# Re-timed set-up calendar for the first chunk's projections and the FFN weight preparation, with the startup gathers reordered

A Trainium2 kernel in raw Bass, reviewed for correctness before it was run.

## The reference

~~~python
import numpy as np
import jax
import jax.numpy as jnp
def _softmax(x, axis=-1):
    return jax.nn.softmax(x, axis=axis)
def _gelu(x):
    return jax.nn.gelu(x, approximate=True)
def _silu(x):
    return jax.nn.silu(x)
def _sigmoid(x):
    return jax.nn.sigmoid(x)
def _layernorm(x, axis=-1, eps=1e-05):
    m = jnp.mean(x, axis=axis, keepdims=True)
    v = jnp.var(x, axis=axis, keepdims=True)
    return (x - m) / jnp.sqrt(v + eps)
def _scatter_add(tgt, idx, src, axis=0):
    return tgt.at[idx].add(src)
def _segment_sum(src, seg, n):
    return jax.ops.segment_sum(src, seg, n)
kernel_name = 'mk_lm_tower_d1_tok_ids1024_r4_026ec1'
def setup_inputs(seed: int=0):
    np.random.seed(seed)
    _w = jnp.asarray
    def _rec_inputs():
        import jax
        import jax.numpy as jnp
        _rk = jax.random.key(seed)
        x = jax.random.randint(jax.random.fold_in(_rk, 1), (2, 1024), 0, 12564, jnp.int32)
        return x
    x = _rec_inputs()
    def _L0_tok_setup():
        import jax, jax.numpy as jnp
        import numpy as np
        VOCAB, DIM, N_DOM, EXP = (50257, 256, 8, 32)
        B, S = (4, 1024)
        key = jax.random.key(seed)
        k1, k2, k3, k4, k5, k6 = jax.random.split(key, 6)
        token_ids = jax.random.randint(k1, (B, S), 0, VOCAB, dtype=jnp.int32)
        dom = jax.random.randint(k2, (VOCAB,), 0, N_DOM, dtype=jnp.int32)
        routed = jax.random.uniform(k3, (VOCAB,)) < 0.2
        domain_map = jnp.where(routed, dom, jnp.int32(-1))
        emb_table = jax.random.normal(k4, (VOCAB, DIM), dtype=jnp.float32) * 0.02
        lim_e = 0.1 * np.sqrt(6.0 / (DIM + EXP))
        lim_p = 0.1 * np.sqrt(6.0 / (EXP + DIM))
        W_exp = jax.random.uniform(k5, (N_DOM, EXP, DIM), minval=-lim_e, maxval=lim_e, dtype=jnp.float32)
        W_proj = jax.random.uniform(k6, (N_DOM, DIM, EXP), minval=-lim_p, maxval=lim_p, dtype=jnp.float32)
        return {'token_ids': token_ids, 'domain_map': domain_map, 'emb_table': emb_table, 'W_exp': W_exp, 'W_proj': W_proj}
    _L0_tok_all = _L0_tok_setup()
    _L0_tok_in = {k: v for k, v in _L0_tok_all.items() if k in ('domain_map', 'emb_table', 'W_exp', 'W_proj')}
    del _L0_tok_all
    def _L0_attn_setup():
        import jax, jax.numpy as jnp
        import numpy as np
        import math
        B, L, D, H = (4, 1024, 256, 16)
        d = D // H
        def _stp_forward(x, Wqkv_w, Wqkv_b, out_w, out_b, W_static, Lambda_raw, Gamma):
            b, l, dm = x.shape
            scale = 1.0 / math.sqrt(d)
            qkv = x @ Wqkv_w.T + Wqkv_b
            qkv = qkv.reshape(b, l, 3, H, d)
            qkv = jnp.transpose(qkv, (2, 0, 3, 1, 4))
            q, k, v = (qkv[0], qkv[1], qkv[2])
            k = k * scale
            retention = 1.0 - jax.nn.sigmoid(Lambda_raw)
            qs = jnp.moveaxis(q, 2, 0)
            ks_ = jnp.moveaxis(k, 2, 0)
            vs = jnp.moveaxis(v, 2, 0)
            def step(state, qkv_t):
                q_t, k_t, v_t = qkv_t
                hebbian = jnp.einsum('bhi,bhj->bhij', v_t, k_t)
                state = retention[None] * state + Gamma[None] * hebbian
                y_t = jnp.einsum('bhij,bhj->bhi', W_static[None] + state, q_t)
                return (state, y_t)
            state0 = jnp.zeros((b, H, d, d), dtype=x.dtype)
            _, ys = jax.lax.scan(step, state0, (qs, ks_, vs))
            y = jnp.transpose(ys, (1, 0, 2, 3)).reshape(b, l, dm)
            return y @ out_w.T + out_b
        key = jax.random.key(seed)
        ks = jax.random.split(key, 8)
        s = 0.02
        x = jax.random.normal(ks[0], (B, L, D), dtype=jnp.float32)
        Wqkv_w = jax.random.normal(ks[1], (3 * D, D), dtype=jnp.float32) * s
        Wqkv_b = jnp.zeros((3 * D,), dtype=jnp.float32)
        out_w = jax.random.normal(ks[2], (D, D), dtype=jnp.float32) * s
        out_b = jnp.zeros((D,), dtype=jnp.float32)
        W_static = jax.random.normal(ks[3], (H, d, d), dtype=jnp.float32) * s
        Lambda_raw = jax.random.uniform(ks[4], (H, d, d), dtype=jnp.float32, minval=-3.0, maxval=3.0)
        g = 0.5 / math.sqrt(d)
        Gamma = jax.random.uniform(ks[5], (H, d, d), dtype=jnp.float32, minval=-g, maxval=g)
        return {'x': x, 'Wqkv_w': Wqkv_w, 'Wqkv_b': Wqkv_b, 'out_w': out_w, 'out_b': out_b, 'W_static': W_static, 'Lambda_raw': Lambda_raw, 'Gamma': Gamma}
    _L0_attn_all = _L0_attn_setup()
    _L0_attn_in = {k: v for k, v in _L0_attn_all.items() if k in ('Wqkv_w', 'Wqkv_b', 'out_w', 'out_b', 'W_static', 'Lambda_raw', 'Gamma')}
    del _L0_attn_all
    def _L0_ffn_setup():
        import jax, jax.numpy as jnp
        import numpy as np
        QMAX = 127.0
        EPS = 1e-08
        def _quantize_per_token(x):
            amax = jnp.clip(jnp.max(jnp.abs(x), axis=-1, keepdims=True), EPS, None)
            scale = amax / QMAX
            x_q = jnp.clip(jnp.round(x / scale), -128, 127)
            return (x_q, scale)
        def _quantize_per_channel(w):
            amax = jnp.clip(jnp.max(jnp.abs(w), axis=-1, keepdims=True), EPS, None)
            scale = amax / QMAX
            w_q = jnp.clip(jnp.round(w / scale), -128, 127)
            return (w_q, scale)
        key = jax.random.key(seed)
        k1, k2, k3 = jax.random.split(key, 3)
        B, S, DIN, DOUT = (8, 1024, 256, 256)
        x = jax.random.normal(k1, (B, S, DIN), dtype=jnp.float32)
        weight = jax.random.normal(k2, (DOUT, DIN), dtype=jnp.float32) * 0.02
        bias = jax.random.normal(k3, (DOUT,), dtype=jnp.float32)
        return {'x': x, 'weight': weight, 'bias': bias}
    _L0_ffn_all = _L0_ffn_setup()
    _L0_ffn_in = {k: v for k, v in _L0_ffn_all.items() if k in ('weight', 'bias')}
    del _L0_ffn_all
    return {'x': x, 'L0_tok_domain_map': _L0_tok_in['domain_map'], 'L0_tok_emb_table': _L0_tok_in['emb_table'], 'L0_tok_W_exp': _L0_tok_in['W_exp'], 'L0_tok_W_proj': _L0_tok_in['W_proj'], 'L0_attn_Wqkv_w': _L0_attn_in['Wqkv_w'], 'L0_attn_Wqkv_b': _L0_attn_in['Wqkv_b'], 'L0_attn_out_w': _L0_attn_in['out_w'], 'L0_attn_out_b': _L0_attn_in['out_b'], 'L0_attn_W_static': _L0_attn_in['W_static'], 'L0_attn_Lambda_raw': _L0_attn_in['Lambda_raw'], 'L0_attn_Gamma': _L0_attn_in['Gamma'], 'L0_ffn_weight': _L0_ffn_in['weight'], 'L0_ffn_bias': _L0_ffn_in['bias']}
def reference(x, L0_tok_domain_map, L0_tok_emb_table, L0_tok_W_exp, L0_tok_W_proj, L0_attn_Wqkv_w, L0_attn_Wqkv_b, L0_attn_out_w, L0_attn_out_b, L0_attn_W_static, L0_attn_Lambda_raw, L0_attn_Gamma, L0_ffn_weight, L0_ffn_bias):
    import jax
    import jax.numpy as jnp
    def _L0_tok_ref(token_ids, domain_map, emb_table, W_exp, W_proj):
        import jax, jax.numpy as jnp
        import numpy as np
        VOCAB, DIM, N_DOM, EXP = (50257, 256, 8, 32)
        B, S = (4, 1024)
        base = emb_table[token_ids]
        dom = domain_map[token_ids]
        out = base
        n_domains = W_exp.shape[0]
        for d in range(n_domains):
            mask = (dom == d)[..., None].astype(base.dtype)
            expanded = jnp.einsum('bsd,ed->bse', base, W_exp[d])
            corr = jnp.einsum('bse,de->bsd', expanded, W_proj[d])
            out = out + 0.1 * corr * mask
        return out
    def _L0_attn_ref(x, Wqkv_w, Wqkv_b, out_w, out_b, W_static, Lambda_raw, Gamma):
        import jax, jax.numpy as jnp
        import numpy as np
        import math
        B, L, D, H = (4, 1024, 256, 16)
        d = D // H
        def _stp_forward(x, Wqkv_w, Wqkv_b, out_w, out_b, W_static, Lambda_raw, Gamma):
            b, l, dm = x.shape
            scale = 1.0 / math.sqrt(d)
            qkv = x @ Wqkv_w.T + Wqkv_b
            qkv = qkv.reshape(b, l, 3, H, d)
            qkv = jnp.transpose(qkv, (2, 0, 3, 1, 4))
            q, k, v = (qkv[0], qkv[1], qkv[2])
            k = k * scale
            retention = 1.0 - jax.nn.sigmoid(Lambda_raw)
            qs = jnp.moveaxis(q, 2, 0)
            ks_ = jnp.moveaxis(k, 2, 0)
            vs = jnp.moveaxis(v, 2, 0)
            def step(state, qkv_t):
                q_t, k_t, v_t = qkv_t
                hebbian = jnp.einsum('bhi,bhj->bhij', v_t, k_t)
                state = retention[None] * state + Gamma[None] * hebbian
                y_t = jnp.einsum('bhij,bhj->bhi', W_static[None] + state, q_t)
                return (state, y_t)
            state0 = jnp.zeros((b, H, d, d), dtype=x.dtype)
            _, ys = jax.lax.scan(step, state0, (qs, ks_, vs))
            y = jnp.transpose(ys, (1, 0, 2, 3)).reshape(b, l, dm)
            return y @ out_w.T + out_b
        return _stp_forward(x, Wqkv_w, Wqkv_b, out_w, out_b, W_static, Lambda_raw, Gamma)
    def _L0_ffn_ref(x, weight, bias):
        import jax, jax.numpy as jnp
        import numpy as np
        QMAX = 127.0
        EPS = 1e-08
        def _quantize_per_token(x):
            amax = jnp.clip(jnp.max(jnp.abs(x), axis=-1, keepdims=True), EPS, None)
            scale = amax / QMAX
            x_q = jnp.clip(jnp.round(x / scale), -128, 127)
            return (x_q, scale)
        def _quantize_per_channel(w):
            amax = jnp.clip(jnp.max(jnp.abs(w), axis=-1, keepdims=True), EPS, None)
            scale = amax / QMAX
            w_q = jnp.clip(jnp.round(w / scale), -128, 127)
            return (w_q, scale)
        B, S, DIN = x.shape
        w_q, w_scale = _quantize_per_channel(weight.astype(jnp.float32))
        x_flat = x.reshape(-1, DIN).astype(jnp.float32)
        x_q, x_scale = _quantize_per_token(x_flat)
        out = jnp.matmul(x_q, w_q.T) * x_scale * w_scale.T
        out = out.reshape(B, S, -1) + bias
        return out.astype(x.dtype)
    h = _L0_tok_ref(x, L0_tok_domain_map, L0_tok_emb_table, L0_tok_W_exp, L0_tok_W_proj)
    h = h + _L0_attn_ref(_layernorm(h, axis=-1), L0_attn_Wqkv_w, L0_attn_Wqkv_b, L0_attn_out_w, L0_attn_out_b, L0_attn_W_static, L0_attn_Lambda_raw, L0_attn_Gamma)
    h = h + _L0_ffn_ref(_layernorm(h, axis=-1), L0_ffn_weight, L0_ffn_bias)
    return h
_drawn_inputs = setup_inputs
def setup_inputs(seed=0):
    import zlib
    import numpy as np
    out = dict(_drawn_inputs(seed))
    spreads = {'L0_attn_Wqkv_b': (0.0, 0.8), 'L0_attn_out_b': (0.0, 2.0)}
    factors = {'L0_tok_W_exp': 56.125,
     'L0_tok_W_proj': 57.013,
     'L0_attn_Lambda_raw': 8.0,
     'L0_attn_Gamma': 8.0,
     'L0_attn_W_static': 64.0,
     'L0_ffn_weight': 5.826}
    for name, (base, spread) in spreads.items():
        noise = np.random.default_rng([zlib.crc32(name.encode()), seed]).standard_normal(out[name].shape)
        drawn = base * np.exp(spread * noise) if base else spread * noise
        out[name] = jnp.asarray(drawn.astype(out[name].dtype))
    for name, factor in factors.items():
        out[name] = (out[name] * factor).astype(out[name].dtype)
    return out
~~~

## The kernel before

This version passed the check below.

Parts that the change does not touch are left out, as marked.

~~~python
from contextlib import ExitStack
import numpy as np
import concourse.bass as bass
from concourse import mybir
from concourse.alu_op_type import AluOpType as ALU
F32 = mybir.dt.float32
BF16 = mybir.dt.bfloat16
I32 = mybir.dt.int32
ACT = mybir.ActivationFunctionType
AX = mybir.AxisListType
P = 128
BATCH, SEQ, DIM, HEADS, HD = 2, 1024, 256, 16, 16
TOKENS = BATCH * SEQ
NTILE = TOKENS // P
T = 512
TT = T // P
NC = TOKENS // T
KD = DIM // P
HG = HEADS * HD // P
UNITS = HG * HD
NB = 4
NA = HD // NB
PARTS = 3
NDOM, EXP = 8, 32
ROUND = 12582912.0
QMAX, QEPS, LNEPS = 127.0, 1e-8, 1e-5
WAKE = 10
LAG = 8
LEAD = 4
NVR, NVG, NU, NZ = 2, 8, 8, 16
FRONT, BACK, OWN = 1, -1, 0
PE_PLAN = [(0, OWN, "q", 1), (5, BACK, "attn", 0), (5.5, BACK, "attn", 1), (7, FRONT, "base_t", 0),
           (7.5, FRONT, "base_t", 1), (8.5, FRONT, "expand", 0), (9.2, FRONT, "expand", 1), (10, BACK, "xq_t", 0),
           (10.5, BACK, "xq_t", 1), (12, BACK, "ffn", 0), (12.5, BACK, "ffn", 1), (13, FRONT, "masked_t", 0),
           (13.5, FRONT, "masked_t", 1), (14.5, FRONT, "corr", 0), (15.2, FRONT, "corr", 1), (18, FRONT, "xhat_t", 0),
           (18.5, FRONT, "xhat_t", 1), (19.5, FRONT, "v", 0), (20.1, FRONT, "v", 1), (21, FRONT, "v_less", 0), (21.2, FRONT, "v_less", 1), (22, FRONT, "v_less2", 0),
           (22.2, FRONT, "v_less2", 1), (22.5, FRONT, "k", 0), (23.5, FRONT, "k", 1), (24.5, FRONT, "q", 0)]
ACT_PLAN = [(1, OWN, "q", 1), (4, BACK, "y", 1), (5.5, BACK, "attn", 0), (6, BACK, "attn", 1), (6.4, BACK, "sqrt2", 0), (6.8, BACK, "sqrt2", 1), (7.3, BACK, "xhat2", 0), (7.7, BACK, "xhat2", 1),
            (7.5, FRONT, "base_t", 0), (8, FRONT, "base_t", 1), (9, BACK, "quant", 0), (9.4, BACK, "quant", 1), (10.5, BACK, "xq_t", 0),
            (11, BACK, "xq_t", 1), (13.8, FRONT, "masked_t", 0), (14.2, FRONT, "masked_t", 1),
            (15, FRONT, "corr", 0), (15.6, FRONT, "corr", 1), (16.4, FRONT, "sqrt1", 0), (16.8, FRONT, "sqrt1", 1), (17.3, FRONT, "xhat", 0), (17.7, FRONT, "xhat", 1), (18.5, FRONT, "xhat_t", 0),
            (19, FRONT, "xhat_t", 1), (20, OWN, "y", 0), (20.4, FRONT, "v_hi", 0), (21, FRONT, "v_hi", 1),
            (21.5, FRONT, "v_mid", 0), (22, FRONT, "v_mid", 1), (22.5, FRONT, "v_lo", 0), (23, FRONT, "v_lo", 1), (23.2, FRONT, "k", 0), (24.4, FRONT, "k", 1),
            (25.5, FRONT, "q", 0)]
DVE_PLAN = [(6, BACK, "stat2", 0), (6.3, BACK, "stat2", 1), (7, BACK, "rstd2", 0), (7.4, BACK, "rstd2", 1), (8, BACK, "amax", 0), (8.4, BACK, "amax", 1),
            (9.3, FRONT, "mask", 0), (9.8, FRONT, "mask", 1), (13, BACK, "out", 0), (13.4, BACK, "out", 1),
            (15.2, FRONT, "stat1", 0), (16, FRONT, "stat1", 1), (17, FRONT, "rstd1", 0), (17.4, FRONT, "rstd1", 1)]
POOL_PLAN = [(9, BACK, "bias", 0)]
PE_SETUP = [(-30, "base_t", 0), (-29.9, "wake", 4), (-29.5, "expand", 0), (-29, "base_t", 1), (-28.9, "wake", 3), (-28, "expand", 1), (-27, "masked_t", 0), (-26.9, "wake", 2), (-26.5, "corr", 0), (-26, "masked_t", 1), (-25.9, "wake", 1), (-25, "corr", 1), (-24.5, "wake", 5), (-24, "xhat_t", 0), (-23.5, "wake", 6), (-23, "xhat_t", 1), (-22, "wake", 7),
 (-20, "v", 0), (-19, "v_less", 0), (-18, "k", 0), (-17, "v_less2", 0), (-16, "k", 1), (-0.5, "q", 0), (3.5, "v", 1), (3.6, "v_less", 1), (3.7, "v_less2", 1), (5, "w_t", 0), (5.5, "w_t", 1), (9, "q", 1)]
PE_SETUP = [(-30, "base_t", 0), (-29.9, "wake", 4), (-29.5, "expand", 0), (-29, "base_t", 1), (-28.9, "wake", 3), (-28, "expand", 1), (-27, "masked_t", 0), (-26.9, "wake", 2), (-26.5, "corr", 0), (-26, "masked_t", 1), (-25.9, "wake", 1), (-25, "corr", 1), (-24.5, "wake", 5), (-24, "xhat_t", 0), (-23.5, "wake", 6), (-23, "xhat_t", 1), (-22, "wake", 7),
 (-20, "v", 0), (-19, "k", 0), (-18.5, "v_less", 0), (-17, "v_less2", 0), (-16, "v", 1), (-15, "q", 0), (-14, "v_less", 1), (-13, "v_less2", 1), (-4, "k", 1), (5, "w_t", 0), (5.5, "w_t", 1), (9, "q", 1)]
ACT_SETUP = [(-30, "base_t", 0), (-29.5, "base_t", 1), (-28.5, "w_scale", 0), (-28.4, "b_scale", 0), (-28.3, "select", 0), (-27, "masked_t", 0), (-26, "masked_t", 1), (-25, "corr", 0), (-24.5, "sqrt1", 0), (-24.2, "xhat", 0), (-24.1, "corr", 1), (-23.9, "xhat_t", 0), (-23.5, "sqrt1", 1), (-23, "xhat", 1), (-22, "xhat_t", 1),
 (-20, "v_hi", 0), (-18, "v_mid", 0), (-17.5, "k", 0), (-17, "v_lo", 0), (-16, "v_hi", 1), (-15, "v_mid", 1), (-14, "v_lo", 1), (-13, "q", 0), (-3, "k", 1), (10, "bo_hi", 0), (12, "bo_mid", 0), (14, "bo_lo", 0), (4, "w_round", 0), (6, "w_hi", 0), (9, "w_mid", 0), (9, "q", 1)]
DVE_SETUP = [(-30, "mask", 0), (-29, "mask", 1), (-28, "stat1", 0), (-27, "rstd1", 0), (-26, "stat1", 1), (-25, "rstd1", 1), (11, "bo_less", 0), (13, "bo_less2", 0), (3, "w_amax", 0), (5, "w_deq", 0), (7, "w_res", 0), (10, "w_lo", 0)]
def calendar(plan, setup, lead):
    at = {}
    first = {(name, half) for _, name, half in setup}
    for phase in range(-3, NC + 3):
        for tau, kind, name, half in plan:
            c = phase + kind
            if 0 <= c < NC and (c > 0 or (name, half) not in first):
                when = tau + phase * UNITS + lead
                at.setdefault(int(when // 1), []).append((when, name, c, half))
    for tau, name, half in setup:
        at.setdefault(int((tau + lead) // 1), []).append((tau + lead, name, 0, half))
    return {slot: [entry[1:] for entry in sorted(todo)] for slot, todo in at.items()}
def tower_kernel(nc, ids, domain_map, table, w_exp, w_proj, w_q, w_k, w_v, b_q, b_k, b_v, w_o, b_o,
                 static, lam, gam, w_f, b_f, dom_of_col, ident, first_rows, sel_v, sel_y, out):
    pe_at = calendar(PE_PLAN, PE_SETUP, LEAD)
    act_at = calendar(ACT_PLAN, ACT_SETUP, LEAD)
    dve_at = calendar(DVE_PLAN, DVE_SETUP, 0)
    pool_at = calendar(POOL_PLAN, [], 0)
    SLOTS = range(-3 * UNITS, (NC + 1) * UNITS)
    uses = [key for slot in SLOTS for key in pe_at.get(slot, []) if not key[0].startswith(("v_less", "wake"))]
    use = {key: (n % 2, n // 2) for n, key in enumerate(uses)}
    def unit(g):
        c, n = divmod(g, UNITS)
        hg, m = divmod(n, HD)
        return c, n, hg, m % NA, m // NA
    with ExitStack() as ctx:
        def sb(name, shape, dt=F32):
            return ctx.enter_context(nc.sbuf_tensor(name, shape, dt))
        def ps(name, shape, dt=F32):
            return ctx.enter_context(nc.psum_tensor(name, shape, dt))
        def sem(name):
            return ctx.enter_context(nc.semaphore(name))
        ids_sb = sb("ids_sb", [P, NTILE], I32)
        wexp = sb("wexp", [P, KD, NDOM * EXP])
        wproj = sb("wproj", [P, KD, DIM])
        wq = sb("wq", [P, KD, DIM])
        wk = sb("wk", [P, KD, DIM])
        wv = sb("wv", [P, KD, DIM])
        wo = sb("wo", [P, HG, DIM])
        wf = sb("wf", [P, KD, DIM])
        wf_parts = sb("wf_parts", [P, PARTS, KD, DIM], BF16)
        bq = sb("bq", [P, HG])
        bk = sb("bk", [P, HG])
        bk4 = sb("bk4", [P, HG])
        bv = sb("bv", [P, HG])
        bo = sb("bo", [P, DIM])
        bf = sb("bf", [P, DIM])
        wst = sb("wst", [P, HG, P])
        lam_sb = sb("lam_sb", [P, UNITS])
        gam_sb = sb("gam_sb", [P, UNITS])
        domcol = sb("domcol", [P, NDOM * EXP])
        idf = sb("idf", [P, P])
        idb = sb("idb", [P, P], BF16)
        rows32 = sb("rows32", [PARTS * 32, P])
        rows = sb("rows", [PARTS * 32, P], BF16)
        bo_part = sb("bo_part", [P, PARTS - 1, DIM], BF16)
        bo_rows = sb("bo_rows", [PARTS * 32, DIM], BF16)
        neg_idb = sb("neg_idb", [P, P], BF16)
        selv32 = sb("selv32", [P, NB, P])
        selv = sb("selv", [P, NB, P], BF16)
        sely = sb("sely", [P, NB, 32])
        rnd = sb("rnd", [P, 1])
        rnd_neg = sb("rnd_neg", [P, 1])
        one_root = sb("one_root", [P, 1])
        dom_i = sb("dom_i", [P, NTILE], I32)
        dom_f = sb("dom_f", [P, NTILE])
        tok = sb("tok", [P, NTILE, DIM])
        emb_t = sb("emb_t", [P, KD, T])
        act_t = sb("act_t", [P, KD, T])
        masked = sb("masked", [P, TT, DIM])
        tmp_f = sb("tmp_f", [P, TT, DIM])
        tmp_b = sb("tmp_b", [P, TT, DIM])
        xq = sb("xq", [P, TT, DIM], BF16)
        xq_t = sb("xq_t", [P, KD, T], BF16)
        kk = sb("kk", [P, 2, HG, T])
        q_sb = sb("q_sb", [P, HG, T])
        v_part = [sb(f"v_part{p}", [P, HG, T], BF16) for p in range(PARTS)]
        v_rows = sb("v_rows", [PARTS * 32, 2, HG, NA, T], BF16)
        y_t = sb("y_t", [P, HG, T])
        vg = sb("vg", [P, NVG, T])
        uu = sb("uu", [P, NU, T])
        carry = sb("carry", [P, UNITS])
        zz = sb("zz", [P, NZ, T])
        bn = sb("bn", [P, 2, TT, 6])
        mv = sb("mv", [P, 2, TT, 2])
        ve = sb("ve", [P, 2, TT])
        sd = sb("sd", [P, 2, TT])
        nr = sb("nr", [P, 2, 4, TT])
        rstd = sb("rstd", [P, 2, TT])
        nmr = sb("nmr", [P, 2, TT])
        am = sb("am", [P, TT])
        xs = sb("xs", [P, TT])
        xinv = sb("xinv", [P, TT])
        wam = sb("wam", [P, KD])
        ws = sb("ws", [P, KD])
        winv = sb("winv", [P, KD])
        vr_ps = ps("vr_ps", [P, NVR, T])
        q_ps = ps("q_ps", [P, HG, T])
        y_ps = ps("y_ps", [P, T])
        scr = ps("scr", [P, 2, T])
        r_ps = ps("r_ps", [P, T])
        scr_two = [scr[:, i, :].rearrange("p (b d) -> p b d", b=2) for i in range(2)]
        scr_bf = [scr[:, i, 0:T // 2].bitcast(BF16).rearrange("p (k t) -> p k t", k=KD) for i in range(2)]
        s_ids = sem("s_ids")
        s_ident, s_lam = sem("s_ident"), sem("s_lam")
        s_w_exp, s_w_proj, s_w_qkv, s_w_unit, s_w_back = (
            sem(n) for n in ("s_w_exp", "s_w_proj", "s_w_qkv", "s_w_unit", "s_w_back"))
        s_base = [[sem(f"s_base{c}_{h}") for h in range(2)] for c in range(NC)]
        s_dom = [[sem(f"s_dom{c}_{h}") for h in range(2)] for c in range(NC)]
        s_const = sem("s_const")
        s_scaled = sem("s_scaled")
        s_bk4 = sem("s_bk4")
        s_cast = sem("s_cast")
        s_sel = sem("s_sel")
        s_sig = sem("s_sig")
        s_ret = sem("s_ret")
        s_full = [sem("s_full0"), sem("s_full1")]
        s_free = [sem("s_free0"), sem("s_free1")]
        s_var = [sem("s_var1"), sem("s_var2")]
        s_sqrt = [sem("s_sqrt1"), sem("s_sqrt2")]
        s_rstd = [sem("s_rstd1"), sem("s_rstd2")]
        s_xhat = [sem("s_xhat1"), sem("s_xhat2")]
        s_vleft = [sem("s_vleft0"), sem("s_vleft1")]
        s_vpart = [sem("s_vhi"), sem("s_vmid")]
        s_vrows = [sem(f"s_vrows{p}") for p in range(PARTS)]
        s_amax = sem("s_amax")
        s_round = sem("s_round")
        s_xq = sem("s_xq")
        s_h2b = sem("s_h2b")
        s_stored = sem("s_stored")
        s_vr = sem("s_vr")
        s_vg = sem("s_vg")
        s_u = sem("s_u")
        s_scan = sem("s_scan")
        s_carry = sem("s_carry")
        s_z = sem("s_z")
        s_y = sem("s_y")
        s_yt = sem("s_yt")
        s_bo = sem("s_bo")
        s_wq = sem("s_wq")
        s_dve = sem("s_dve")
        def filled(eng, name, c, h):
            bank, before = use[name, c, h]
            eng.wait_ge(s_full[bank], before + 1)
            return bank
        def taken(eng, name, c, h):
            bank, before = use[name, c, h]
            eng.wait_ge(s_free[bank], before + 1)
        block = ctx.enter_context(nc.Block())
        @block.sync
        def _(sp):
            sp.dma_start(ids_sb[:], ids).then_inc(s_ids, 16)
            sp.dma_start(idf[:], ident).then_inc(s_ident, 16)
            sp.dma_start(lam_sb[:], lam).then_inc(s_lam, 16)
            for dst, src in ((wexp, w_exp), (domcol, dom_of_col)):
                sp.dma_start(dst[:], src).then_inc(s_w_exp, 16)
            sp.dma_start(wproj[:], w_proj).then_inc(s_w_proj, 16)
            for dst, src in ((wv, w_v), (bv, b_v), (wk, w_k), (bk, b_k), (wq, w_q), (bq, b_q)):
                sp.dma_start(dst[:], src).then_inc(s_w_qkv, 16)
            for dst, src in ((gam_sb, gam), (wst, static), (selv32, sel_v), (sely, sel_y)):
                sp.dma_start(dst[:], src).then_inc(s_w_unit, 16)
            for dst, src in ((wf, w_f), (wo, w_o), (bo, b_o), (rows32, first_rows), (bf, b_f)):
                sp.dma_start(dst[:], src).then_inc(s_w_back, 16)
            out_v = out.rearrange("b (c t p) d -> (b c) p t d", c=2 * SEQ // T, p=P)
            def move_v(c):
                if c >= 2:
                    sp.wait_ge(s_vr, UNITS * (c - 1))
                for p in range(PARTS):
                    if p < PARTS - 1:
                        sp.wait_ge(s_vpart[p], HG * (c + 1))
                    else:
                        taken(sp, "v", c, 0)
                        taken(sp, "v", c, 1)
                    for a in range(NA):
                        sp.dma_start(v_rows[32 * p:32 * p + 32, c % 2, :, a, :],
                                     v_part[p][32 * a:32 * a + 32, :, :]).then_inc(s_vrows[p], 16)
            def store(c):
                for h in range(2):
                    taken(sp, "ffn", c, h)
                    sp.dma_start(out_v[2 * c + h], tok[:, TT * c + 2 * h:TT * c + 2 * h + 2, :]).then_inc(s_stored, 16)
            move_v(0)
            for c in range(1, NC):
                if c >= 2:
                    store(c - 2)
                move_v(c)
            store(NC - 2)
            store(NC - 1)
            sp.wait_ge(s_stored, 16 * 2 * NC)
        @block.gpsimd
        def _(pool):
            pool.wait_ge(s_ids, 16)
            def gather(c, t):
                ix = bass.IndirectOffsetOnAxis(ap=ids_sb[:, TT * c + t:TT * c + t + 1], axis=0)
                pool.indirect_dma_start(tok[:, TT * c + t, :], None, table, ix).then_inc(s_base[c][t // 2], 16)
            def domain(c, t):
                ix = bass.IndirectOffsetOnAxis(ap=ids_sb[:, TT * c + t:TT * c + t + 1], axis=0)
                pool.indirect_dma_start(dom_i[:, TT * c + t:TT * c + t + 1], None, domain_map, ix)\
                    .then_inc(s_dom[c][t // 2], 16)
            def bias(c, _):
                pool.wait_ge(s_xhat[1], 2 * c + 2)
                if c == 0:
                    pool.wait_ge(s_w_back, 80)
                h = tok[:, TT * c:TT * c + TT, :]
                pool.tensor_tensor(h, h, bf[:].rearrange("p (o d) -> p o d", o=1).to_broadcast([P, TT, DIM]),
                                   ALU.add).then_inc(s_h2b, 1)
            stage = {"bias": bias}
            for c in range(NC):
                for h in range(2):
                    for t in (2 * h, 2 * h + 1):
                        gather(c, t)
                    for t in (2 * h, 2 * h + 1):
                        domain(c, t)
            for slot in SLOTS:
                if 0 <= slot < NC * UNITS:
                    c, n, hg, a, b = unit(slot)
                    if n % HD == 0:
                        taken(pool, "k", c, hg)
                    pool.wait_ge(s_vg, slot + 1)
                    if slot >= NU:
                        pool.wait_ge(s_scan, slot - NU + 1)
                    pool.tensor_tensor(uu[:, slot % NU, :], vg[:, slot % NVG, :], kk[:, c % 2, hg, :],
                                       ALU.mult).then_inc(s_u, 1)
                for name, c, h in pool_at.get(slot, []):
                    stage[name](c, h)
        @block.scalar
        def _(act):
            act.wait_ge(s_lam, 16)
            act.activation(lam_sb[:], lam_sb[:], ACT.Sigmoid).then_inc(s_sig, 1)
            act.wait_ge(s_const, 1)
            act.activation(one_root[:], rnd[:], ACT.Sqrt)
            act.wait_ge(s_ident, 16)
            act.activation(idb[:], idf[:], ACT.Copy).then_inc(s_cast, 1)
            act.activation(neg_idb[:], idf[:], ACT.Copy, scale=-1.0).then_inc(s_cast, 1)
            def w_scale(*_):
                act.wait_ge(s_w_proj, 16)
                act.activation(wproj[:], wproj[:], ACT.Copy, scale=0.1).then_inc(s_scaled, 1)
            def b_scale(*_):
                act.wait_ge(s_w_qkv, 96)
                act.activation(bk4[:], bk[:], ACT.Copy, scale=HD ** -0.5).then_inc(s_bk4, 1)
            def select(*_):
                act.wait_ge(s_w_unit, 64)
                act.activation(selv[:], selv32[:], ACT.Copy).then_inc(s_sel, 1)
            def evacuate(name, dst, reader):
                def step(c, h):
                    bank = filled(act, name, c, h)
                    if c >= 1 and reader:
                        filled(act, reader[0], c - 1, h if reader[1] is None else reader[1])
                    act.activation(dst[:, :, T // 2 * h:T // 2 * (h + 1)], scr_two[bank], ACT.Copy)\
                       .then_inc(s_free[bank], 1)
                return step
            def residual(name):
                def step(c, h):
                    bank = filled(act, name, c, h)
                    act.activation(tok[:, TT * c + 2 * h:TT * c + 2 * h + 2, :], scr_two[bank], ACT.Copy)\
                       .then_inc(s_free[bank], 1)
                return step
            def q(c, hg):
                bank = filled(act, "q", c, hg)
                if c >= 1:
                    act.wait_ge(s_y, (UNITS * (c - 1) + HD * (hg + 1)) // NA)
                act.activation(q_sb[:, hg, :], scr[:, bank, :], ACT.Identity, bias=bq[:, hg:hg + 1])
                act.activation(q_ps[:, hg, :], scr[:, bank, :], ACT.Identity, bias=bq[:, hg:hg + 1])\
                   .then_inc(s_free[bank], 1)
            def v_part_of(p):
                def step(c, hg):
                    bank = filled(act, "v", c, hg)
                    if p:
                        act.wait_ge(s_vleft[p - 1], HG * c + hg + 1)
                    if c >= 1 and hg == 0:
                        act.wait_ge(s_vrows[p], 16 * NA * c)
                        if c == 1:
                            act.wait_ge(s_vr, HD)
                    act.activation(v_part[p][:, hg, :], scr[:, bank, :], ACT.Identity, bias=bv[:, hg:hg + 1])\
                       .then_inc(s_free[bank] if p == PARTS - 1 else s_vpart[p], 1)
                return step
            def k(c, hg):
                bank = filled(act, "k", c, hg)
                if c == 0:
                    act.wait_ge(s_bk4, 1)
                if c >= 2:
                    act.wait_ge(s_u, UNITS * (c - 1))
                act.activation(kk[:, c % 2, hg, :], scr[:, bank, :], ACT.Identity, bias=bk4[:, hg:hg + 1],
                               scale=HD ** -0.5).then_inc(s_free[bank], 1)
            def y(c, hg):
                act.wait_ge(s_y, (UNITS * c + HD * (hg + 1)) // NA)
                if c >= 1:
                    filled(act, "attn", c - 1, 1)
                act.activation(y_t[:, hg, :], y_ps[:], ACT.Copy).then_inc(s_yt, 1)
            def sqrt(n):
                def step(c, h):
                    act.wait_ge(s_var[n], 2 * c + h + 1)
                    two = slice(2 * h, 2 * h + 2)
                    act.activation(sd[:, n, two], ve[:, n, two], ACT.Sqrt).then_inc(s_sqrt[n], 1)
                return step
            def xhat(n, dst):
                def step(c, h):
                    if n == 0 and c >= 1:
                        filled(act, "xhat_t", c - 1, h)
                    act.wait_ge(s_rstd[n], 2 * c + h + 1)
                    for t in (2 * h, 2 * h + 1):
                        last = act.activation(dst[:, t, :], tok[:, TT * c + t, :], ACT.Identity,
                                              bias=nmr[:, n, t:t + 1], scale=rstd[:, n, t:t + 1])
                    last.then_inc(s_xhat[n], 1)
                return step
            def quant(c, h):
                act.wait_ge(s_amax, 2 * c + h + 1)
                for t in (2 * h, 2 * h + 1):
                    last = act.activation(tmp_b[:, t, :], tmp_b[:, t, :], ACT.Identity, bias=rnd[:],
                                          scale=xinv[:, t:t + 1])
                last.then_inc(s_round, 1)
                act.wait_ge(s_round, 2 * c + h + 1)
                if c >= 1:
                    filled(act, "xq_t", c - 1, h)
                two = slice(2 * h, 2 * h + 2)
                act.activation(xq[:, two, :], tmp_b[:, two, :], ACT.Identity, bias=rnd_neg[:]).then_inc(s_xq, 1)
            def xq_evac(c, h):
                bank = filled(act, "xq_t", c, h)
                if c >= 1:
                    filled(act, "ffn", c - 1, h)
                act.activation(xq_t[:, :, T // 2 * h:T // 2 * (h + 1)], scr_bf[bank], ACT.Copy)\
                   .then_inc(s_free[bank], 1)
            def bo_hi(*_):
                act.wait_ge(s_w_back, 80)
                act.activation(rows[:], rows32[:], ACT.Copy)
                act.activation(bo_part[:, 0, :], bo[:], ACT.Copy).then_inc(s_bo, 1)
            def bo_mid(*_):
                act.wait_ge(s_bo, 2)
                act.activation(bo_rows[0:32, :], bo_part[0:32, 0, :], ACT.Copy)
                act.activation(bo_rows[32:64, :], bo[32:64, :], ACT.Copy)
                act.activation(bo_part[:, 1, :], bo[:], ACT.Copy).then_inc(s_bo, 1)
            def bo_lo(*_):
                act.wait_ge(s_bo, 4)
                act.activation(bo_rows[64:96, :], bo[64:96, :], ACT.Copy).then_inc(s_bo, 1)
            def w_round(*_):
                act.wait_ge(s_wq, 1)
                for k_ in range(KD):
                    last = act.activation(wf[:, k_, :], wf[:, k_, :], ACT.Identity, bias=rnd[:],
                                          scale=winv[:, k_:k_ + 1])
                last.then_inc(s_wq, 1)
            def w_hi(*_):
                for k_ in range(KD):
                    bank = filled(act, "w_t", 0, k_)
                    last = act.activation(wf_parts[:, 0, k_, :], scr[:, bank, 0:DIM], ACT.Copy)
                last.then_inc(s_wq, 1)
            def w_mid(*_):
                taken(act, "w_t", 0, 0)
                taken(act, "w_t", 0, 1)
                act.activation(wf_parts[:, 1], wf[:], ACT.Copy).then_inc(s_wq, 1)
            stage = {"base_t": evacuate("base_t", emb_t, ("corr", None)), "masked_t": evacuate("masked_t", emb_t, None),
                     "xhat_t": evacuate("xhat_t", act_t, ("q", 1)),
                     "corr": residual("corr"), "attn": residual("attn"),
                     "q": q, "v_hi": v_part_of(0), "v_mid": v_part_of(1), "v_lo": v_part_of(2), "k": k, "y": y, "sqrt1": sqrt(0),
                     "sqrt2": sqrt(1), "xhat": xhat(0, tmp_f), "xhat2": xhat(1, tmp_b), "quant": quant,
                     "xq_t": xq_evac, "w_scale": w_scale, "b_scale": b_scale, "select": select,
                     "w_round": w_round, "bo_hi": bo_hi, "bo_mid": bo_mid, "bo_lo": bo_lo, "w_hi": w_hi, "w_mid": w_mid}
            for slot in SLOTS:
                if 0 <= slot < NC * UNITS:
                    act.wait_ge(s_vr, slot + 1)
                    if slot >= NVG:
                        act.wait_ge(s_u, slot - NVG + 1)
                    n = slot % UNITS
                    act.activation(vg[:, slot % NVG, :], vr_ps[:, slot % NVR, :], ACT.Copy,
                                   scale=gam_sb[:, n:n + 1]).then_inc(s_vg, 1)
                for name, c, h in act_at.get(slot, []):
                    stage[name](c, h)
        @block.vector
        def _(dve):
            chain = [0]
            saved = {}
            def link(ins):
                chain[0] += 1
                ins.then_inc(s_dve, 1)
                dve.wait_ge(s_dve, chain[0])
            dve.memset(rnd[:], ROUND)
            dve.memset(rnd_neg[:], -ROUND).then_inc(s_const, 1)
            dve.wait_ge(s_sig, 1)
            dve.tensor_scalar(r_ps[:, 0:UNITS], lam_sb[:], -1.0, 1.0, ALU.mult, ALU.add).then_inc(s_ret, 1)
            dve.wait_ge(s_w_exp, 32)
            def mask(c, h):
                dve.wait_ge(s_dom[c][h], 16 * 2)
                two = slice(TT * c + 2 * h, TT * c + 2 * h + 2)
                link(dve.tensor_copy(dom_f[:, two], dom_i[:, two]))
                bank = filled(dve, "expand", c, h)
                if c >= 1:
                    filled(dve, "masked_t", c - 1, h)
                for i in range(2):
                    t = 2 * h + i
                    last = dve.scalar_tensor_tensor(masked[:, t, :], domcol[:], dom_f[:, TT * c + t:TT * c + t + 1],
                                                    scr_two[bank][:, i, :], ALU.is_equal, ALU.mult)
                last.then_inc(s_free[bank], 1)
            def stats(n, name):
                def step(c, h):
                    taken(dve, name, c, h)
                    for t in (2 * h, 2 * h + 1):
                        last = dve.bn_stats(bn[:, n, t, :], tok[:, TT * c + t, :])
                    link(last)
                    for t in (2 * h, 2 * h + 1):
                        last = dve.bn_aggr(mv[:, n, t, :], bn[:, n, t, :])
                    link(last)
                    two = slice(2 * h, 2 * h + 2)
                    dve.tensor_scalar(ve[:, n, two], mv[:, n, two, 1], LNEPS, None, ALU.add).then_inc(s_var[n], 1)
                return step
            def rsqrt(n):
                def step(c, h):
                    dve.wait_ge(s_sqrt[n], 2 * c + h + 1)
                    two = slice(2 * h, 2 * h + 2)
                    r0, sq, vs, fix = (nr[:, n, i, two] for i in range(4))
                    link(dve.reciprocal(r0, sd[:, n, two]))
                    link(dve.tensor_tensor(sq, r0, r0, ALU.mult))
                    link(dve.tensor_tensor(vs, sq, ve[:, n, two], ALU.mult))
                    link(dve.tensor_scalar(fix, vs, -0.5, 1.5, ALU.mult, ALU.add))
                    link(dve.tensor_tensor(rstd[:, n, two], r0, fix, ALU.mult))
# ... lines 468 to 476 left out
            def finish(c, h):
# ... lines 478 to 484 left out
                last.then_inc(s_free[bank], 1)
            def bo_less(*_):
                dve.wait_ge(s_bo, 1)
                dve.tensor_tensor(bo[:], bo[:], bo_part[:, 0, :], ALU.subtract).then_inc(s_bo, 1)
            def bo_less2(*_):
                dve.wait_ge(s_bo, 3)
                dve.tensor_tensor(bo[:], bo[:], bo_part[:, 1, :], ALU.subtract).then_inc(s_bo, 1)
            def w_amax(*_):
                dve.wait_ge(s_w_back, 80)
                link(dve.tensor_reduce(wam[:], wf[:], AX.X, ALU.max, apply_absolute_value=True))
                link(dve.tensor_scalar(ws[:], wam[:], QEPS, 1.0 / QMAX, ALU.max, ALU.mult))
                dve.reciprocal(winv[:], ws[:]).then_inc(s_wq, 1)
            def w_deq(*_):
                dve.wait_ge(s_wq, 2)
                for k_ in range(KD):
                    last = dve.tensor_scalar(wf[:, k_, :], wf[:, k_, :], -ROUND, ws[:, k_:k_ + 1], ALU.add, ALU.mult)
                last.then_inc(s_wq, 1)
            def w_res(*_):
                dve.wait_ge(s_wq, 4)
                for k_ in range(KD):
                    bank = filled(dve, "w_t", 0, k_)
                    dve.tensor_tensor(wf[:, k_, :], scr[:, bank, 0:DIM], wf_parts[:, 0, k_, :], ALU.subtract)\
                       .then_inc(s_free[bank], 1)
            def w_lo(*_):
                dve.wait_ge(s_wq, 5)
                dve.tensor_tensor(wf_parts[:, 2], wf[:], wf_parts[:, 1], ALU.subtract).then_inc(s_wq, 1)
# ... lines 511 to 524 left out
            def product(g):
# ... lines 526 to 533 left out
                dve.tensor_tensor(x, x, q, ALU.mult).then_inc(s_z, 1)
            stage = {"mask": mask, "stat1": stats(0, "corr"), "rstd1": rsqrt(0), "stat2": stats(1, "attn"),
                     "rstd2": rsqrt(1), "amax": amax, "out": finish, "w_amax": w_amax, "bo_less": bo_less, "bo_less2": bo_less2, "w_deq": w_deq,
                     "w_res": w_res, "w_lo": w_lo}
            for slot in SLOTS:
                if 2 < slot <= NC * UNITS + 1 and slot % 2:
# ... lines 540 to 549 left out
        def _(pe):
# ... lines 551 to 591 left out
            def v(c, hg):
# ... lines 593 to 598 left out
                last.then_inc(s_full[bank], 1)
            def v_less(p):
                def step(c, hg):
                    bank, _ = use["v", c, hg]
# ... lines 603 to 635 left out
            def wake(_, n):
                for _ in range(n):
                    pe.matmul(y_ps[:, 0:P], idf[:], idf[:], start=True, stop=True)
            def w_t(_, k_):
                bank = scratch("w_t", 0, k_)
                pe.wait_ge(s_wq, 3)
                for o in range(KD):
                    last = pe.transpose(scr[:, bank, P * o:P * o + P], wf[:, o, P * k_:P * k_ + P], idf[:])
                last.then_inc(s_full[bank], 1)
            stage = {"base_t": transposes("base_t", lambda c, t: tok[:, TT * c + t, :],
# ... lines 646 to 650 left out
                     "xhat_t": transposes("xhat_t", lambda c, t: tmp_f[:, t, :],
                                          lambda c, h: pe.wait_ge(s_xhat[0], 2 * c + h + 1), idf, scr_two),
                     "v": v, "v_less": v_less(0), "v_less2": v_less(1), "k": channel_major("k", wk), "q": channel_major("q", wq),
                     "xq_t": transposes("xq_t", lambda c, t: xq[:, t, :], lambda c, h: pe.wait_ge(s_xq, 2 * c + h + 1),
                                        idb, scr_bf),
                     "attn": attn, "ffn": ffn, "w_t": w_t, "wake": wake}
            operand = {"expand": "base_t", "corr": "masked_t", "v": "xhat_t", "k": "xhat_t", "q": "xhat_t"}
            def spread(g):
# ... lines 659 to 704 left out
def kernel(**inputs):
# ... lines 706 to 756 left out
    for name, a in arrays.items():
        arrays[name] = a = np.ascontiguousarray(a)
        args[name] = nc.dram_tensor(f"in_{name}", a.shape, mybir.dt.from_np(a.dtype), kind="ExternalInput").ap()
    out = nc.dram_tensor("out_h", (BATCH, SEQ, DIM), F32, kind="ExternalOutput").ap()
# ... lines 761 to 764 left out
~~~

## The change

The change moves work that the first scan units do not need out of the prologue. The second head group's v, its v_less passes, k and the q projections of chunk 0 now run among the first units, and the FFN weight quantisation and the bias split shift a few slots later on PE, ACT and DVE to make room. On the Pool queue each chunk now issues its four embedding gathers before its four domain lookups, so the embedding rows arrive sooner. Scratch banks and semaphore thresholds are still derived from the calendar through `use`.

~~~diff
--- before.py
+++ after.py
@@ -48,12 +48,12 @@
 POOL_PLAN = [(9, BACK, "bias", 0)]
 PE_SETUP = [(-30, "base_t", 0), (-29.9, "wake", 4), (-29.5, "expand", 0), (-29, "base_t", 1), (-28.9, "wake", 3), (-28, "expand", 1), (-27, "masked_t", 0), (-26.9, "wake", 2), (-26.5, "corr", 0), (-26, "masked_t", 1), (-25.9, "wake", 1), (-25, "corr", 1), (-24.5, "wake", 5), (-24, "xhat_t", 0), (-23.5, "wake", 6), (-23, "xhat_t", 1), (-22, "wake", 7),
  (-20, "v", 0), (-19, "v_less", 0), (-18, "k", 0), (-17, "v_less2", 0), (-16, "k", 1), (-0.5, "q", 0), (3.5, "v", 1), (3.6, "v_less", 1), (3.7, "v_less2", 1), (5, "w_t", 0), (5.5, "w_t", 1), (9, "q", 1)]
 PE_SETUP = [(-30, "base_t", 0), (-29.9, "wake", 4), (-29.5, "expand", 0), (-29, "base_t", 1), (-28.9, "wake", 3), (-28, "expand", 1), (-27, "masked_t", 0), (-26.9, "wake", 2), (-26.5, "corr", 0), (-26, "masked_t", 1), (-25.9, "wake", 1), (-25, "corr", 1), (-24.5, "wake", 5), (-24, "xhat_t", 0), (-23.5, "wake", 6), (-23, "xhat_t", 1), (-22, "wake", 7),
- (-20, "v", 0), (-19, "k", 0), (-18.5, "v_less", 0), (-17, "v_less2", 0), (-16, "v", 1), (-15, "q", 0), (-14, "v_less", 1), (-13, "v_less2", 1), (-4, "k", 1), (5, "w_t", 0), (5.5, "w_t", 1), (9, "q", 1)]
+ (-20, "v", 0), (-18.5, "v_less", 0), (-19, "k", 0), (-17, "v_less2", 0), (-2.5, "q", 0), (2, "v", 1), (4, "v_less", 1), (6, "v_less2", 1), (8, "k", 1), (7, "w_t", 0), (7.5, "w_t", 1), (11, "q", 1)]
 ACT_SETUP = [(-30, "base_t", 0), (-29.5, "base_t", 1), (-28.5, "w_scale", 0), (-28.4, "b_scale", 0), (-28.3, "select", 0), (-27, "masked_t", 0), (-26, "masked_t", 1), (-25, "corr", 0), (-24.5, "sqrt1", 0), (-24.2, "xhat", 0), (-24.1, "corr", 1), (-23.9, "xhat_t", 0), (-23.5, "sqrt1", 1), (-23, "xhat", 1), (-22, "xhat_t", 1),
- (-20, "v_hi", 0), (-18, "v_mid", 0), (-17.5, "k", 0), (-17, "v_lo", 0), (-16, "v_hi", 1), (-15, "v_mid", 1), (-14, "v_lo", 1), (-13, "q", 0), (-3, "k", 1), (10, "bo_hi", 0), (12, "bo_mid", 0), (14, "bo_lo", 0), (4, "w_round", 0), (6, "w_hi", 0), (9, "w_mid", 0), (9, "q", 1)]
-DVE_SETUP = [(-30, "mask", 0), (-29, "mask", 1), (-28, "stat1", 0), (-27, "rstd1", 0), (-26, "stat1", 1), (-25, "rstd1", 1), (11, "bo_less", 0), (13, "bo_less2", 0), (3, "w_amax", 0), (5, "w_deq", 0), (7, "w_res", 0), (10, "w_lo", 0)]
+ (-20, "v_hi", 0), (-18, "v_mid", 0), (-17.5, "k", 0), (-17, "v_lo", 0), (3, "v_hi", 1), (5, "v_mid", 1), (7, "v_lo", 1), (-1, "q", 0), (8.8, "k", 1), (11, "bo_hi", 0), (13, "bo_mid", 0), (15, "bo_lo", 0), (6, "w_round", 0), (8, "w_hi", 0), (10, "w_mid", 0), (11.3, "q", 1)]
+DVE_SETUP = [(-30, "mask", 0), (-29, "mask", 1), (-28, "stat1", 0), (-27, "rstd1", 0), (-26, "stat1", 1), (-25, "rstd1", 1), (12, "bo_less", 0), (14, "bo_less2", 0), (5, "w_amax", 0), (7, "w_deq", 0), (9, "w_res", 0), (11, "w_lo", 0)]
 def calendar(plan, setup, lead):
     at = {}
     first = {(name, half) for _, name, half in setup}
     for phase in range(-3, NC + 3):
@@ -259,13 +259,12 @@
                 pool.tensor_tensor(h, h, bf[:].rearrange("p (o d) -> p o d", o=1).to_broadcast([P, TT, DIM]),
                                    ALU.add).then_inc(s_h2b, 1)
             stage = {"bias": bias}
             for c in range(NC):
-                for h in range(2):
-                    for t in (2 * h, 2 * h + 1):
-                        gather(c, t)
-                    for t in (2 * h, 2 * h + 1):
-                        domain(c, t)
+                for t in range(TT):
+                    gather(c, t)
+                for t in range(TT):
+                    domain(c, t)
             for slot in SLOTS:
                 if 0 <= slot < NC * UNITS:
                     c, n, hg, a, b = unit(slot)
                     if n % HD == 0:
~~~

## The check

The check is the build for the chip, then a run in the instruction-level simulator with its race detector on. The run must end, and the outputs must be finite and agree with the reference within bounds. The ways it can end:

A. it passes
B. a data race: two accesses to the same memory (SBUF, PSUM or DRAM) that nothing orders, a PSUM bank conflict among them
C. a semaphore race: a wait that different increments can meet, or an increment or clear that is not ordered with a wait and can change what the wait sees
D. deadlock or hang: instructions wait on each other for ever, whether the build finds the cycle, the simulator stops, or the run times out
E. NaN or inf turns up in an output or on the way
F. wrong values: finite, but they differ from the reference by more than the check allows
G. a read of memory that was never written or still holds another tile's data, or an access out of bounds
H. the build refuses the kernel: no space, an operand or instruction that the hardware rules do not allow, or a check of the builder such as low-precision accumulation
I. the chip stops the program with an error

## The review, before the run

The riskiest area is the two-bank scratch `scr`. Its banks come from calendar order: `use = {key: (n % 2, n // 2) ...}`. Moving a setup entry therefore changes which bank every later user gets.

**PE order, chunk 0 (times include LEAD = 4).** The first ten uses are base_t, expand, masked_t, corr and xhat_t, n = 0..9. Then:
- v0 at -16 (n=10, bank 0)
- k0 at -15 (n=11, bank 1)
- q0 at 1.5 (n=12, bank 0)
- v1 at 6 (n=13, bank 1)

Slot 11 now mixes two sources. `PE_PLAN` has `(7, FRONT, "base_t", 0)` and `(7.5, FRONT, "base_t", 1)`. For c=1 these fall in phase 0, at 11 and 11.5. The setup `(7, "w_t", 0), (7.5, "w_t", 1)` also gives 11 and 11.5. `sorted(todo)` breaks ties by name, so the order is:
- base_t(1,0), n=14, bank 0
- w_t 0, n=15, bank 1, before = 7
- base_t(1,1), n=16, bank 0
- w_t 1, n=17, bank 1, before = 8

In the old version w_t sat at 9 and 9.5 with nothing between. They were n=15 and n=16, in different banks.

**Consequence for w_t.** Both halves now share bank 1.
- PE: `bank = scratch("w_t", 0, k_)` must hold w_t 1 until `s_free[1]` reaches 8. The body of `scratch` is not shown, but it is the only place in `w_t` where PE can honour `s_free`. The earlier odd uses n = 1, 3, ..., 13 give seven increments, so the eighth must come from freeing w_t 0.
- The only release of w_t is in DVE `w_res`: `.then_inc(s_free[bank], 1)`. It comes after `dve.wait_ge(s_wq, 4)`.
- `s_wq` counts w_amax 1, w_round 2, w_deq 3, w_hi 4. So `w_res` needs `w_hi` to be complete.
- ACT `w_hi` loops over both halves with `filled(act, "w_t", 0, k_)` and increments `s_wq` only after the last one. For w_t 1 that is `s_full[1] >= 9`.

The cycle is: w_t 1 on PE waits for `w_res`, `w_res` waits for `w_hi`, and `w_hi` waits for w_t 1. No other instruction increments these semaphores.

There is probably a second obstruction. `w_hi` sits in ACT slot 12, behind that slot's `act.wait_ge(s_vr, slot + 1)`. If PE issues unit 12's spread only after its slot 11 work, ACT does not even reach `w_hi`. Either way PE, ACT and DVE stop, and Pool and SP starve behind them.

**Other places checked**
- v1 now fills at PE slot 6, and `v_lo` 1 frees it at ACT slot 11. w_t 0 waits for that, and ACT can reach it: vg(11) needs `s_vr` >= 12, which PE's spread of unit 11 gives ahead of w_t 0, and `s_u >= 4`, and the first eight Pool products have no scan wait.
- q0 on ACT at slot 3 is behind vg(3), which needs no product. `q_ps` and `q_sb` come later than before, and their reader's guard is in left-out lines. The later chunks rely on the same guard.
- k1 on ACT is at 12.8. Pool first needs it at unit 16, through `taken(pool, "k", c, hg)`.
- `move_v(0)` waits for both v halves, so v_rows become available after ACT slot 11. `v_part_of` holds chunk 1 with `act.wait_ge(s_vr, HD)`, which points to the first 16 units reading `v_part` directly.
- The later w_amax, w_round and w_deq keep their `s_wq` order. bo_hi, bo_less, bo_mid, bo_less2 and bo_lo keep theirs on `s_bo`.
- Gathers and domain lookups still signal `s_base[c][t // 2]` and `s_dom[c][t // 2]` with two DMAs each. Only the issue order changed.
- Shapes, dtypes, operands and arithmetic are untouched, so there is no new build refusal or numeric change.

The least trustworthy place is the pair of w_t entries at 7 and 7.5 against the base_t plan entries at the same times. Everything before slot 11 looks ordered, so the stop should be the first failure.

Chances: A 3%, B 3%, C 1%, D 90%, E 0.5%, F 1%, G 0.5%, H 0.5%, I 0.5%.
Forecast: D.

## The result

The version deadlocked.

~~~text
DeadlockException: Deadlock detected!
simulate(): machine quiescent with 5 timeline(s) still parked — deadlock:
  core 0 I-1565: parked on SemWait { wait: SyncWait { sync_type: semaphore, id: 164, ant_name: Some("s_wq"), wait_mode: sem_ge_imm, wait_value: Some(4), wait_reg: None }, receive_overhead_ns: 11 }
  core 0 I-2749: parked on SemWait { wait: SyncWait { sync_type: semaphore, id: 134, ant_name: Some("s_free1"), wait_mode: sem_ge_imm, wait_value: Some(8), wait_reg: None }, receive_overhead_ns: 12 }
  core 0 I-285: parked on SemWait { wait: SyncWait { sync_type: semaphore, id: 156, ant_name: Some("s_vg"), wait_mode: sem_ge_imm, wait_value: Some(13), wait_reg: None }, receive_overhead_ns: 8 }
  core 0 I-746: parked on SemWait { wait: SyncWait { sync_type: semaphore, id: 155, ant_name: Some("s_vr"), wait_mode: sem_ge_imm, wait_value: Some(13), wait_reg: None }, receive_overhead_ns: 4 }
  core 0 I-90: parked on SemWait { wait: SyncWait { sync_type: semaphore, id: 145, ant_name: Some("s_vhi"), wait_mode: sem_ge_imm, wait_value: Some(4), wait_reg: None }, receive_overhead_ns: 0 }
  Core 0: ACT waits for PE, PE waits for ACT.
  Core 0: ACT is stuck at I-746 (EventSemaphore, just before kernel.py:416): s_vr (Sem155) is 12 and must be >= 13. PE I-2755 (Matmult, kernel.py:669) would add 1, but comes 5 instructions after I-2749, where PE is stuck; 115 more instructions would add to it.
  Core 0: PE is stuck at I-2749 (EventSemaphore, just before kernel.py:642): s_free1 (Sem134) is 7 and must be >= 8. ACT I-775 (Activation, kernel.py:316) would add 1, but comes 19 instructions after I-746, where ACT is stuck; 37 more instructions would add to it.
  Core 0: SP is stuck at I-90 (DMACopy, kernel.py:230): s_vhi (Sem145) is 2 and must be >= 4. ACT I-840 (Activation, kernel.py:327) would add 1, but comes 60 instructions after I-746, where ACT is stuck; 5 more instructions would add to it.
  Core 0: PL is stuck at I-285 (EventSemaphore, just before kernel.py:275): s_vg (Sem156) is 12 and must be >= 13. ACT I-747 (Activation, kernel.py:416) would add 1, but comes 1 instruction after I-746, where ACT is stuck; 115 more instructions would add to it.
  Core 0: DVE is stuck at I-1565 (EventSemaphore, just before kernel.py:505): s_wq (Sem164) is 3 and must be >= 4. ACT I-754 (Activation, kernel.py:397) would add 1, but comes 5 instructions after I-746, where ACT is stuck; 2 more instructions would add to it.
~~~

## The repair

A later version passed the same check. Against the failing version:

~~~diff
--- before.py
+++ after.py
@@ -43,22 +43,22 @@
             (21.5, FRONT, "v_mid", 0), (22, FRONT, "v_mid", 1), (22.5, FRONT, "v_lo", 0), (23, FRONT, "v_lo", 1), (23.2, FRONT, "k", 0), (24.4, FRONT, "k", 1),
             (25.5, FRONT, "q", 0)]
 DVE_PLAN = [(6, BACK, "stat2", 0), (6.3, BACK, "stat2", 1), (7, BACK, "rstd2", 0), (7.4, BACK, "rstd2", 1), (8, BACK, "amax", 0), (8.4, BACK, "amax", 1),
             (9.3, FRONT, "mask", 0), (9.8, FRONT, "mask", 1), (13, BACK, "out", 0), (13.4, BACK, "out", 1),
             (15.2, FRONT, "stat1", 0), (16, FRONT, "stat1", 1), (17, FRONT, "rstd1", 0), (17.4, FRONT, "rstd1", 1)]
 POOL_PLAN = [(9, BACK, "bias", 0)]
 PE_SETUP = [(-30, "base_t", 0), (-29.9, "wake", 4), (-29.5, "expand", 0), (-29, "base_t", 1), (-28.9, "wake", 3), (-28, "expand", 1), (-27, "masked_t", 0), (-26.9, "wake", 2), (-26.5, "corr", 0), (-26, "masked_t", 1), (-25.9, "wake", 1), (-25, "corr", 1), (-24.5, "wake", 5), (-24, "xhat_t", 0), (-23.5, "wake", 6), (-23, "xhat_t", 1), (-22, "wake", 7),
  (-20, "v", 0), (-19, "v_less", 0), (-18, "k", 0), (-17, "v_less2", 0), (-16, "k", 1), (-0.5, "q", 0), (3.5, "v", 1), (3.6, "v_less", 1), (3.7, "v_less2", 1), (5, "w_t", 0), (5.5, "w_t", 1), (9, "q", 1)]
 PE_SETUP = [(-30, "base_t", 0), (-29.9, "wake", 4), (-29.5, "expand", 0), (-29, "base_t", 1), (-28.9, "wake", 3), (-28, "expand", 1), (-27, "masked_t", 0), (-26.9, "wake", 2), (-26.5, "corr", 0), (-26, "masked_t", 1), (-25.9, "wake", 1), (-25, "corr", 1), (-24.5, "wake", 5), (-24, "xhat_t", 0), (-23.5, "wake", 6), (-23, "xhat_t", 1), (-22, "wake", 7),
- (-20, "v", 0), (-18.5, "v_less", 0), (-19, "k", 0), (-17, "v_less2", 0), (-2.5, "q", 0), (2, "v", 1), (4, "v_less", 1), (6, "v_less2", 1), (8, "k", 1), (7, "w_t", 0), (7.5, "w_t", 1), (11, "q", 1)]
+ (-20, "v", 0), (-18.5, "v_less", 0), (-19, "k", 0), (-17, "v_less2", 0), (-2.5, "q", 0), (0, "v", 1), (2, "v_less", 1), (3, "v_less2", 1), (4, "k", 1), (5.5, "w_t", 0), (6, "w_t", 1), (9.7, "q", 1)]
 ACT_SETUP = [(-30, "base_t", 0), (-29.5, "base_t", 1), (-28.5, "w_scale", 0), (-28.4, "b_scale", 0), (-28.3, "select", 0), (-27, "masked_t", 0), (-26, "masked_t", 1), (-25, "corr", 0), (-24.5, "sqrt1", 0), (-24.2, "xhat", 0), (-24.1, "corr", 1), (-23.9, "xhat_t", 0), (-23.5, "sqrt1", 1), (-23, "xhat", 1), (-22, "xhat_t", 1),
- (-20, "v_hi", 0), (-18, "v_mid", 0), (-17.5, "k", 0), (-17, "v_lo", 0), (3, "v_hi", 1), (5, "v_mid", 1), (7, "v_lo", 1), (-1, "q", 0), (8.8, "k", 1), (11, "bo_hi", 0), (13, "bo_mid", 0), (15, "bo_lo", 0), (6, "w_round", 0), (8, "w_hi", 0), (10, "w_mid", 0), (11.3, "q", 1)]
-DVE_SETUP = [(-30, "mask", 0), (-29, "mask", 1), (-28, "stat1", 0), (-27, "rstd1", 0), (-26, "stat1", 1), (-25, "rstd1", 1), (12, "bo_less", 0), (14, "bo_less2", 0), (5, "w_amax", 0), (7, "w_deq", 0), (9, "w_res", 0), (11, "w_lo", 0)]
+ (-20, "v_hi", 0), (-18, "v_mid", 0), (-17.5, "k", 0), (-17, "v_lo", 0), (1, "v_hi", 1), (2.5, "v_mid", 1), (4, "v_lo", 1), (-1, "q", 0), (4.9, "k", 1), (11, "bo_hi", 0), (13, "bo_mid", 0), (15, "bo_lo", 0), (5.03, "w_round", 0), (6, "w_hi", 0), (8.5, "w_mid", 0), (10, "q", 1)]
+DVE_SETUP = [(-30, "mask", 0), (-29, "mask", 1), (-28, "stat1", 0), (-27, "rstd1", 0), (-26, "stat1", 1), (-25, "rstd1", 1), (12, "bo_less", 0), (14, "bo_less2", 0), (2.8, "w_amax", 0), (5, "w_deq", 0), (6.56, "w_res", 0), (10, "w_lo", 0)]
 def calendar(plan, setup, lead):
     at = {}
     first = {(name, half) for _, name, half in setup}
     for phase in range(-3, NC + 3):
         for tau, kind, name, half in plan:
             c = phase + kind
             if 0 <= c < NC and (c > 0 or (name, half) not in first):
                 when = tau + phase * UNITS + lead
                 at.setdefault(int(when // 1), []).append((when, name, c, half))
~~~

## Why

**Fault.** Banks of `scr` follow calendar order: `use = {key: (n % 2, n // 2) for n, key in enumerate(uses)}`. The change moved the PE entries to `(7, "w_t", 0), (7.5, "w_t", 1)`, which are 11 and 11.5 with `LEAD`. The chunk 1 entries `(7, FRONT, "base_t", 0)` and `(7.5, FRONT, "base_t", 1)` land on the same times, and `sorted(todo)` breaks the ties by name. PE slot 11 is therefore:
- base_t(1,0): n=14, bank 0
- w_t 0: n=15, bank 1, before 7
- base_t(1,1): n=16, bank 0
- w_t 1: n=17, bank 1, before 8

Both w_t halves share bank 1. In the version before, they were n=15 and n=16, in different banks.

**Order of events.**
- PE fills w_t 0. This needs seven frees of bank 1, the last from v_lo 1 in ACT slot 11. It then reaches w_t 1, which wants `s_free1` >= 8. The report gives 7, just before the transpose in `w_t`.
- The use to be freed is w_t 0, and only DVE `w_res` frees it. `w_res` first executes `dve.wait_ge(s_wq, 4)`, and `s_wq` is 3.
- The fourth increment comes from the last activation of ACT `w_hi`, in slot 12. It stands behind that slot's `act.wait_ge(s_vr, slot + 1)`, which wants 13 and finds 12.
- The thirteenth increment of `s_vr` is a PE matmul placed 5 instructions after the stuck wait, behind w_t 1.

So PE waits for DVE, DVE for ACT and ACT for PE. The report shortens this to "ACT waits for PE, PE waits for ACT". It names I-775 as the next ACT instruction that adds to `s_free1`. By its line that is `q`, a later user of the bank and not the holder. Pool (`s_vg`) and SP (`s_vhi`) are starved.

A second, tighter cycle lies in the code. `w_hi` increments `s_wq` only after both halves, and so waits for w_t 1 itself. With both halves in one bank, moving `w_hi` earlier on ACT alone would not have helped (not run).

**Repair.** On PE, k 1 goes to 8 and w_t to 9.5 and 10, ahead of base_t of chunk 1. Then k 1 is n=14 (bank 0), w_t 0 is n=15 (bank 1) and w_t 1 is n=16 (bank 0). Both halves can be filled together. This removes the shared bank.

By calendar arithmetic, several ACT moves must go with it, because PE now waits in earlier slots:
- `v_lo` 1 to slot 8, since w_t 0 in PE slot 9 needs that free.
- `w_round` to slot 9, since w_t 0 waits for `s_wq` >= 3.
- `k` 1 to slot 8, since w_t 1 in PE slot 10 needs bank 0 freed eight times.
- `w_hi` to slot 10, since base_t(1,0), now n=17 in bank 1, needs `w_res`. A `w_hi` in slot 12 would again stand behind unit 12's `s_vr`.

These cure the cycle rather than hide it: no wait or check was removed.

The gather and domain order did not cause it, because the passing version keeps it. The moves of q 1, `w_mid` and `w_lo` are not on the cycle.

**Not settled.** The repair ran only as a whole, so no part is shown to be necessary by itself. Whether the DVE moves of `w_amax`, `w_deq` and `w_res` were needed depends on lines left out. The body of `scratch` is also left out, but the reported 8 equals n // 2 for n=17.

## On a chip

A chip would hang too: the waits are in the program, and each engine's sequencer meets them in the order of its own stream, so none of the three can be satisfied. This rests on the code and on the Trainium skill's page "Debugging Trainium Hangs", which lists an unsatisfiable set of semaphore waits as a cause of kernel hangs; no chip run is shown.

## The review in hindsight

The review was right, in letter and in place. The deciding step was to merge `PE_SETUP` with the chunk 1 entries of `PE_PLAN`, add `LEAD`, and apply the tie-break of `sorted(todo)`. That gave w_t 1 as n=17 and the wait `s_free[1]` >= 8, which is the report's number.

Two statements were loose. "Moving a setup entry therefore changes which bank every later user gets" is too wide: a move can change the position only of the entry itself and of the uses it passes. "No other instruction increments these semaphores" is wrong: `s_free` is incremented by many stages, and the report counts further adders for both `s_free1` and `s_wq`. What holds is that all increments that could help stand behind a stuck wait, and the argument needed that form.

The obstruction that the review called "probably a second" one is where ACT actually stopped, at `s_vr` >= 13. ACT never reached `w_hi`, whose wait would close the inner cycle through both w_t halves. Whether unit 12's spread follows slot 11's work lay in left-out lines, so the hedge there was fair.

## What to carry to other kernels

When buffers rotate by position in a schedule, moving or tying one entry can change the banks of other users, so recompute the table after each retiming, ties included. If a consumer needs two fills before it releases either, check that the two fills get different buffers. Then, for each wait that moves, check that the instruction satisfying it does not stand behind another engine's wait for something later in the waiter's own stream.
